# A change to a kernel

A Trainium2 kernel in raw Bass. Each change is traced through the code before it is run; then its result is given, and at the end why.

## The inputs

From the reference program:

~~~python
kernel_name = 'mk_perceiver_d2_seqx_r4_96bbb4'
~~~

The reference program's inputs, by name, type and shape:

~~~text
x: float32 [8, 64, 256]
ctx_768: float32 [8, 1601, 192]
L0_xattn_Wq: float32 [256, 512]
L0_xattn_Wk: float32 [192, 512]
L0_xattn_Wv: float32 [192, 512]
L0_xattn_Wout: float32 [512, 256]
L0_xattn_bout: float32 [256]
L0_attn_P_Q: float32 [256, 256]
L0_attn_P_K: float32 [256, 256]
L0_attn_P_V: float32 [256, 256]
L0_attn_P_O: float32 [256, 256]
L0_ffn_w1: float32 [256, 1024]
L0_ffn_b1: float32 [1024]
L0_ffn_w2: float32 [1024, 256]
L0_ffn_b2: float32 [256]
L1_xattn_Wq: float32 [256, 1024]
L1_xattn_Wk: float32 [192, 1024]
L1_xattn_Wv: float32 [192, 1024]
L1_xattn_Wo: float32 [1024, 256]
L1_xattn_bo: float32 [256]
L1_attn_w_qkv: float32 [768, 256]
L1_attn_b_qkv: float32 [768]
L1_attn_ln_gamma: float32 [256]
L1_attn_ln_beta: float32 [256]
L1_ffn_gate_w: float32 [256, 64]
L1_ffn_shared_gate_w: float32 [256, 1]
L1_ffn_shared_gate_up_w: float32 [256, 1024]
L1_ffn_shared_down_w: float32 [512, 256]
L1_ffn_expert_gate_up_w: float32 [64, 256, 256]
L1_ffn_expert_down_w: float32 [64, 128, 256]
~~~

## The kernel

This version passes the check below. Parts that the changes do not touch are left out, as marked.

~~~python
from contextlib import ExitStack
import numpy as np
import concourse.bass as bass
from concourse import mybir
F32 = mybir.dt.float32
F16 = mybir.dt.float16
BF16 = mybir.dt.bfloat16
ALU = mybir.AluOpType
ACT = mybir.ActivationFunctionType
AXX = mybir.AxisListType.X
P = 128
B, S, D = 8, 64, 256
T = B * S
NT = T // P
NK = 1601
CD = 192
C0, C1 = 128, 64
KT = (NK + P - 1) // P
KL = NK - (KT - 1) * P
NH = 16
DK = D // NH
FF = 1024
E, IE, ISH = 64, 128, 512
TOPK, CAPACITY = 8, 128
EPS = 1e-5
ROUND = 1.5 * 2.0 ** 23
PHASES = 6
def rope_tables():
    freq = np.float32(10000.0) ** (-np.arange(0, DK, 2, dtype=np.float32) / np.float32(DK))
    ang = np.arange(S, dtype=np.float32)[:, None] * freq.astype(np.float32)[None, :]
    cos, sin = np.cos(ang).astype(np.float32), np.sin(ang).astype(np.float32)
    c = np.zeros((DK, S), np.float32)
    s = np.zeros((DK, S), np.float32)
    c[0::2], c[1::2] = cos.T, cos.T
    s[0::2], s[1::2] = -sin.T, sin.T
    return np.tile(c, (P // DK, 1)), np.tile(s, (P // DK, 1))
def perceiver(nc, a, out):
    with ExitStack() as ctx:
        def sb(name, floats, dt=F32):
            return ctx.enter_context(nc.sbuf_tensor(name, [P, floats], dt))
        def sem(name):
            return ctx.enter_context(nc.semaphore(name))
        X_ = sb("X", NT * D)
        X = X_[:, :].rearrange("p (t d) -> p t d", t=NT)
        xnT_ = sb("xnT", 2 * T)
        xnT = xnT_[:, :].rearrange("p (k n) -> p k n", k=2)
        QA = sb("QA", 8 * B * P)
        QB = sb("QB", 8 * B * P)
        A = sb("A", 8 * T)
        CX = sb("CX", 2 * 3 * 1602, F16)
        CR = sb("CR", 2 * KT * 386, F16)
# ... lines 52 to 55 left out
        PT = sb("PT", 2 * KT * P, F16)
        On = sb("On", CD)
        WVO = sb("WVO", 4096)
        WQK = sb("WQK", 4096)
# ... lines 60 to 64 left out
        mask16 = sb("mask16", S, BF16)
        one16 = sb("one16", P, BF16)
        small = sb("small", 512)
        PS = ctx.enter_context(nc.psum_tensor("PS", [P, 8, 512], F32))
        XN = Pr[:, 0:NT * D].rearrange("p (t d) -> p t d", t=NT)
        stats = small[:, 0:24].rearrange("p (t s) -> p t s", t=NT)
        mv = small[:, 24:32].rearrange("p (t s) -> p t s", t=NT)
        std = small[:, 32:36]
        rstd = small[:, 36:40]
        bias_x0, bias_f, bias_x1 = (bias_rows[:, i * D:(i + 1) * D] for i in range(3))
        eps_c = small[:, 40:41]
        nmax = small[:, 42:44]
        rden = small[:, 44:45]
        b1_c = small[:, 48:56]
        gel0 = small[:, 56:57]
        gel1 = small[:, 57:58]
        s_ident = sem("s_ident")
        s_const = sem("s_const")
        s_x = sem("s_x")
        s_memset = sem("s_memset")
        vch = sem("vch")
        ach = sem("ach")
        gch = sem("gch")
        count = {"v": 0, "a": 0, "g": 0}
        def vlink(eng, ins):
            count["v"] += 1
            ins.then_inc(vch, 1)
            eng.wait_ge(vch, count["v"])
        def glink(eng, ins):
            count["g"] += 1
            ins.then_inc(gch, 1)
            eng.wait_ge(gch, count["g"])
        LN = {k: sem(f"ln_{k}") for k in ("var", "std", "xn", "T", "xnT")}
        NORMS = {n: (NT * (i + (i > 4)), NT * i) for i, n in enumerate(("l0x", "l0a", "l0f", "l1x", "l1a", "l1m"))}
        def ln_steps(rounds):
            return [[(k, n - k) for k in range(rounds + 1) if 0 <= n - k < NT] for n in range(NT + rounds)]
        def ln_variance_count(rounds):
            order = [kt for step in ln_steps(rounds) for kt in step if kt[0] < rounds]
            return {kt: n + 1 for n, kt in enumerate(order)}
        def ln_vector(v, n, finish=None, affine=None):
            z, (before, _) = LN, NORMS[n]
            rounds = 2 if affine else 1
            count_of = ln_variance_count(rounds)
            def moments(t, src):
                vlink(v, v.bn_stats(stats[:, t, :], src))
                v.bn_aggr(mv[:, t, :], stats[:, t, :]).then_inc(z["var"], 1)
            for k, t in [kt for step in ln_steps(rounds) for kt in step]:
                if k == 0:
                    if finish:
# ... lines 114 to 122 left out
                elif affine:
# ... lines 124 to 127 left out
                    v.scalar_tensor_tensor(out=XN[:, t, :], in0=XN[:, t, :], scalar=rstd[:, t:t + 1], in1=beta,
                                           op0=ALU.mult, op1=ALU.add).then_inc(z["xn"], 1)
                else:
                    v.tensor_scalar(XN[:, t, :], X[:, t, :], mv[:, t, 0:1], rstd[:, t:t + 1],
                                    ALU.subtract, ALU.mult).then_inc(z["xn"], 1)
        def ln_scalar(s, n, rounds=1):
            z, (before, tiles) = LN, NORMS[n]
            count_of = ln_variance_count(rounds)
            def store(t):
                s.wait_ge(z["T"], tiles + t + 1)
                s.copy(xnT[:, :, t * P:(t + 1) * P],
                       PS[:, 6 + t % 2, 0:2 * P].rearrange("p (k n) -> p k n", k=2)).then_inc(z["xnT"], 1)
            for m, step in enumerate(ln_steps(rounds)):
                for k, t in step:
                    if k < rounds:
                        s.wait_ge(z["var"], before + count_of[k, t])
                        s.activation(std[:, t:t + 1], mv[:, t, 1:2], ACT.Sqrt, bias=eps_c).then_inc(z["std"], 1)
                if m > rounds:
                    store(m - rounds - 1)
            store(NT - 1)
        def ln_tensor(pe, n):
            z, tiles = LN, NORMS[n][1]
            if n == "l0x":
                pe.wait_ge(s_ident, 16)
            for t in range(NT):
                pe.wait_ge(z["xn"], tiles + t + 1)
                if t >= 2:
                    pe.wait_ge(z["xnT"], tiles + t - 1)
                for k in range(2):
                    i = pe.transpose(PS[:, 6 + t % 2, k * P:(k + 1) * P], XN[:, t, k * P:(k + 1) * P], ident[:, :])
                i.then_inc(z["T"], 1)
            pe.wait_ge(z["xnT"], tiles + NT)
        class Cross:
            def __init__(self, n, heads, g0):
# ... lines 162 to 202 left out
        def raw_loads(sp, L, batches):
            for b in batches:
                g = L.g0 + b
                if g:
                    sp.wait_ge(L.prep if b else L0.prep, 3 * (b or B))
                sp.dma_start(raw0[:, 0:NK], a["ctxT"][b, 0:C0, :]).then_inc(L.raw, 16)
                sp.dma_start(raw1[0:C1, 0:NK], a["ctxT"][b, C0:CD, :]).then_inc(L.raw, 16)
                sp.dma_start(raw1[C1:P, 0:NK], a["ctxT"][b, C0:CD, :]).then_inc(L.raw, 16)
                sp.dma_start(rawR[:, 0:(KT - 1) * CD].rearrange("p (t c) -> p t c", c=CD),
                             a["ctx"][b, 0:(KT - 1) * P, :].rearrange("(t p) c -> p t c", p=P)).then_inc(L.raw, 16)
                sp.dma_start(rawR[0:KL, (KT - 1) * CD:], a["ctx"][b, (KT - 1) * P:, :]).then_inc(L.raw, 16)
        def cx_of(par):
            return CX[:, par * 3 * 1602:(par + 1) * 3 * 1602].rearrange("p (s n) -> p s n", s=3)
        def cr_of(par):
            return CR[:, par * KT * 386:(par + 1) * KT * 386].rearrange("p (t n) -> p t n", t=KT)
        def context_head(v, L, b, par, n):
# ... lines 219 to 231 left out
            i.then_inc(L.cast, 1)
        def context_rests(g_, L, batches):
            for b in batches:
                cx, cr = cx_of((L.g0 + b) % 2), cr_of((L.g0 + b) % 2)
                if b or L.g0:
                    g_.wait_ge(L.prep if b else L0.prep, 3 * (b or B))
                g_.wait_ge(L.cast, 3 * b + 1)
                g_.tensor_tensor(cx[:, 1, 0:NK], raw0[:, 0:NK], cx[:, 0, 0:NK], ALU.subtract).then_inc(L.prep, 1)
                g_.wait_ge(L.prep, 3 * b + 1)
                g_.wait_ge(L.cast, 3 * b + 2)
                g_.tensor_tensor(cx[C1:P, 2, 0:NK], raw1[C1:P, 0:NK], cx[C1:P, 2, 0:NK], ALU.subtract)\
                    .then_inc(L.prep, 1)
                g_.wait_ge(L.prep, 3 * b + 2)
                g_.wait_ge(L.cast, 3 * b + 3)
                g_.tensor_tensor(cr[:, :, CD + 1:2 * CD + 1], rawR[:, :].rearrange("p (t c) -> p t c", c=CD),
                                 cr[:, :, 0:CD], ALU.subtract).then_inc(L.prep, 1)
        def queries_tensor(pe, L):
            pe.wait_ge(L.wqk, 48)
# ... lines 250 to 266 left out
        def queries_scalar(s, L):
            for j in range(L.np):
                s.wait_ge(L.q, j + 1)
                s.activation(L.xq[:, j, :], PS[:, j % 2, :], ACT.Copy, scale=0.125).then_inc(L.qT, 1)
            for h in range(L.heads):
                for c, q6 in ((0, L.qa6), (1, L.qb6)):
                    s.wait_ge(L.w, 2 * h + c + 1)
                    s.copy(q6[:, :, h // 2, 0, h % 2, :],
                           PS[:, 2 + 2 * (h % 2) + c, :].rearrange("p (b q) -> p b q", b=B)).then_inc(L.wA, 1)
        def queries_vector(v, L):
            for h in range(L.heads):
                for c, q6 in ((0, L.qa6), (1, L.qb6)):
                    v.wait_ge(L.wA, 2 * h + c + 1)
                    v.tensor_tensor(q6[:, :, h // 2, 1, h % 2, :],
                                    PS[:, 2 + 2 * (h % 2) + c, :].rearrange("p (b q) -> p b q", b=B),
                                    q6[:, :, h // 2, 0, h % 2, :], ALU.subtract).then_inc(L.wV, 1)
        CH = [(0, 512), (512, 512), (1024, 512), (1536, NK - 1536)]
        PSf = PS[:, :, :].rearrange("p b n -> p (b n)")
        scores_ps = PSf[:, 0:NK]
        pv_ps = PS[:, 7, 0:2 * CD + 1]
        HGR = [(0, 4, 4, 0), (4, 8, 5, 0), (8, 12, 6, 0), (12, 13, 4, 256)]
        PASSES = 5
# ... lines 289 to 303 left out
        def transposes(pe, L, u, parity, k):
            pr = Pr[:, parity * 1602:parity * 1602 + NK]
            lo, hi, bank, col = HGR[k]
            for t in range(lo, hi):
                w = min(P, NK - t * P)
                i = pe.transpose(PS[0:w, bank, col + (t - lo) * P:col + (t - lo + 1) * P],
                                 pr[:, t * P:t * P + w], ident[:, :])
            i.then_inc(L.tr, 1)
        def turn_result(pe, L, u):
            pe.wait_ge(L.on, u + 1)
            pe.transpose(PS[:, 4, 0:P], On[:, 0:C0], ident[:, :])
            pe.transpose(PS[0:C1, 4, P:2 * P], On[:, C0:CD], ident[:, :]).then_inc(L.otr, 1)
        pt = PT[:, :].rearrange("p (s t q) -> p s t q", s=2, t=KT)
        def attend(pe, L, u, par, k):
            cr = cr_of(par)
            lo, hi, _, _ = HGR[k]
            pe.wait_ge(L.rest, 4 * u + k + 1)
            for t in range(lo, hi):
                w = min(P, NK - t * P)
                pe.matmul(pv_ps, pt[0:w, 0, t, :], cr[0:w, t, 0:2 * CD + 1], start=(t == 0), stop=False)
                i = pe.matmul(pv_ps[:, 0:CD + 1], pt[0:w, 1, t, :], cr[0:w, t, 0:CD + 1],
                              start=False, stop=(t == KT - 1))
            if k == 3:
                i.then_inc(L.pv, 1)
        def turn_most(pe, L, u, parity, prev):
            if prev:
                pe.wait_ge(L.rest, 4 * u)
                pe.wait_ge(L.oT, u - 1)
            pe.wait_ge(L.exp, 2 * u + 1)
            transposes(pe, L, u, parity, 0)
            transposes(pe, L, u, parity, 1)
            pe.wait_ge(L.exp, 2 * u + 2)
            transposes(pe, L, u, parity, 2)
        def turn_last(pe, L, u, parity, prev):
            pe.wait_ge(L.rest, 4 * u + 1)
            if prev:
                turn_result(pe, L, u - 1)
            transposes(pe, L, u, parity, 3)
        def unit_scalar_exp(s, L, u, parity):
            s.wait_ge(L.nmax, u + 1)
            if not isinstance(u, int) or u > 1:
                s.wait_ge(L.tr, 4 * (u - 1))
            for lo, hi in ((0, 1024), (1024, NK)):
                s.activation(Pr[:, parity * 1602 + lo:parity * 1602 + hi], PSf[:, lo:hi], ACT.Exp,
                             bias=nmax[:, parity:parity + 1]).then_inc(L.exp, 1)
        def unit_scalar_heads(s, L, u):
            if not isinstance(u, int) or u > 0:
                s.wait_ge(L.pv, u)
            for k, (lo, hi, bank, col) in enumerate(HGR):
                s.wait_ge(L.tr, 4 * u + k + 1)
                w = P if k < 3 else KL
                s.copy(pt[0:w, 0, lo:hi, :], PS[0:w, bank, col:col + (hi - lo) * P].rearrange("p (t q) -> p t q", q=P))\
                    .then_inc(L.head, 1)
        def unit_vector_max(v, L, u, parity):
            v.wait_ge(L.scores, u + 1)
            v.tensor_reduce(nmax[:, parity:parity + 1], scores_ps, AXX, ALU.max, negate=True).then_inc(L.nmax, 1)
        def unit_vector_rests(v, L, u):
            for k, (lo, hi, bank, col) in enumerate(HGR):
                v.wait_ge(L.head, 4 * u + k + 1)
                w = P if k < 3 else KL
                v.tensor_tensor(pt[0:w, 1, lo:hi, :], PS[0:w, bank, col:col + (hi - lo) * P].rearrange("p (t q) -> p t q", q=P),
                                pt[0:w, 0, lo:hi, :], ALU.subtract).then_inc(L.rest, 1)
        def store_result(v, L, u):
            v.wait_ge(L.otr, u + 1)
            v.tensor_copy(L.oa[:, u, :], PS[:, 4, 0:P])
            v.tensor_copy(L.ob[:, u, :], PS[0:C1, 4, P:2 * P]).then_inc(L.oT, 1)
        def normalise(v, L, u):
            v.wait_ge(L.pv, u + 1)
            v.reciprocal(rden, pv_ps[:, CD:CD + 1]).then_inc(L.yx, 1)
            if not isinstance(u, int) or u > 0:
                v.wait_ge(L.otr, u)
            v.wait_ge(L.yx, 2 * u + 1)
            v.tensor_scalar(On[:, :], pv_ps[:, CD + 1:], rden, None, ALU.mult).then_inc(L.yx, 1)
            v.wait_ge(L.yx, 2 * u + 2)
            v.scalar_tensor_tensor(out=On[:, :], in0=pv_ps[:, 0:CD], scalar=rden, in1=On[:, :],
                                   op0=ALU.mult, op1=ALU.add).then_inc(L.on, 1)
        PAIRS = B // 2
        def over_batch_pairs(eng, first, body):
            with eng.Fori(first, PAIRS - 1) as i:
                body(i * 2, False)
            body(B - 2, True)
# ... lines 385 to 409 left out
        def units_scalar(s, L):
            n = L.np
            unit_scalar_exp(s, L, 0, 0)
            def pair(b, last):
                for s_ in range(2 * n):
                    u = b * n + s_
                    unit_scalar_heads(s, L, u)
                    if s_ < 2 * n - 1 or not last:
                        unit_scalar_exp(s, L, u + 1, (s_ + 1) % 2)
            pair(0, False)
            over_batch_pairs(s, 1, pair)
# ... lines 421 to 458 left out
        def project_scalar(s, L):
            for j in range(L.np):
                s.wait_ge(L.av, j + 1)
                s.copy(L.xq[:, j, :], PS[:, j % 2, :]).then_inc(L.ao, 1)
        def project_vector(v, L):
            v.wait_ge(L.bias, 16)
            row_ = bias_x1 if L.g0 else bias_x0
            for t in range(NT):
                i = v.tensor_tensor(X[:, t, :], X[:, t, :], row_, ALU.add)
            vlink(v, i)
        def project_finish(L):
            def finish(v, t):
                v.wait_ge(L.y, t + 1)
                return v.tensor_tensor(X[:, t, :], PS[:, 2 + t, 0:D], X[:, t, :], ALU.add)
            return finish
# ... lines 474 to 477 left out
        def cross_loads_qk(sp, L, w):
            sp.dma_start(L.wq, w["wq"].rearrange("(k p) n -> p k n", p=P)).then_inc(L.wqk, 16)
            wk = w["wkT"].rearrange("(j p) c -> p j c", p=P)
            sp.dma_start(L.wk[:, :, 0:CD], wk).then_inc(L.wqk, 16)
            sp.dma_start(L.wk[:, :, CD:256], wk[:, :, C0:CD]).then_inc(L.wqk, 16)
        def cross_loads_vo(sp, L, w):
            sp.dma_start(L.wv[:, 0, :], w["wv"][0:C0, :]).then_inc(L.wvo, 16)
            sp.dma_start(L.wv[0:C1, 1, :], w["wv"][C0:CD, :]).then_inc(L.wvo, 16)
            sp.dma_start(L.wo, w["wo"].rearrange("(j p) n -> p j n", p=P)).then_inc(L.wvo, 16)
        QT = A[:, 0:2 * T].rearrange("p (f n) -> p f n", f=2)
        KB = A[:, 2 * T:6 * T].rearrange("p (f e n) -> p f e n", f=2, e=2)
        OT = A[:, 6 * T:8 * T].rearrange("p (f n) -> p f n", f=2)
# ... lines 490 to 495 left out
        NG = 8
# ... lines 497 to 518 left out
        WA = QA[:, 4096:4096 + 6 * 512].rearrange("p (w k n) -> p w k n", w=6, k=2)
        WB = WQK[:, 0:6 * D].rearrange("p (k w n) -> p w k n", k=2, w=3)
        SA = Self("l0a", True, WA)
        SB = Self("l1a", False, WB)
# ... lines 523 to 525 left out
        def block_of(n):
            return blk[:, (n + 2) % 6, :]
# ... lines 528 to 551 left out
            def attend_of(n):
                f, g = n // 4, n % 4
                pe.wait_ge(L.te, n + 1)
                if n == 0:
                    pe.wait_ge(L.ve, 8)
                for b in range(B):
                    i = pe.matmul(PS[32 * g:32 * g + 32, 6 + f, b * S:(b + 1) * S],
                                  Vb[:, b, f * P + 32 * g:f * P + 32 * g + 32],
                                  PTs[:, g, b // 2, (b % 2) * S:(b % 2 + 1) * S], start=True, stop=True)
                i.then_inc(L.o, 1)
# ... lines 562 to 602 left out
        def self_scalar(s, L):
            for f in range(2):
# ... lines 605 to 609 left out
                else:
                    s.wait_ge(L.p, 2 * f + 1)
                    s.wait_ge(L.wl, 32)
                    s.activation(QT[:, f, :], PS[:, 4 + 2 * f, :], ACT.Identity, bias=b_c[:, f:f + 1]).then_inc(L.qt, 1)
            def exponentials(n):
                s.wait_ge(L.m, n + 1)
                s.activation(block_of(n), block_of(n), ACT.Exp, scale=0.25).then_inc(L.ex, 1)
            def store_turned(n):
                s.wait_ge(L.t, n + 1)
                if n >= 4:
                    s.wait_ge(L.o, n - 3)
                s.copy(PTs[:, n % 4, :, :], PS[:, 4 + n % 2, :].rearrange("p (t q) -> p t q", t=NT)).then_inc(L.te, 1)
            def store_output(f):
                s.wait_ge(L.o, 4 * f + 4)
                if L.rope:
                    s.copy(OT[:, f, :], PS[:, 6 + f, :]).then_inc(L.oe, 1)
                else:
                    s.activation(OT[:, f, :], PS[:, 6 + f, :], ACT.Identity, bias=b_c[:, 4 + f:5 + f]).then_inc(L.oe, 1)
            for n in range(4):
                exponentials(n)
# ... lines 630 to 647 left out
        def by_batch(ap):
            return ap.rearrange("p (b q) -> p b q", b=B)
        def over(ap, shape, axis):
            return ap.unsqueeze(axis).to_broadcast(shape)
        PARTS = ((0, 1), (2, 3), (4, 5), (0, 1))
        def self_vector(v, L):
            if L.rope:
# ... lines 655 to 657 left out
                for n in range(4):
                    if n == 3:
                        v.wait_ge(L.sum, 1)
                    for i, table in enumerate((cosT, sinT)):
                        v.wait_ge(L.p, 2 * n + i + 1)
                        v.tensor_tensor(by_batch(blk[:, PARTS[n][i], :]), by_batch(PS[:, 2 * n + i, :]),
                                        over(table[:, :], [P, B, S], 1), ALU.mult).then_inc(L.pe, 1)
            else:
                v.wait_ge(L.wl, 32)
# ... lines 667 to 669 left out
                for f in range(2):
                    v.wait_ge(L.p, 2 * f + 2)
                    for e in range(2):
                        v.tensor_scalar(KB[:, f, e, :], PS[:, 5 + 2 * f, :], eo[:, e:e + 1], b_eo[:, e, f:f + 1],
                                        ALU.mult, ALU.add).then_inc(L.kb, 1)
            def less_maxima(n):
                sc = PS[:, n % 4, :].rearrange("p (h k) -> p h k", k=S)
                v.wait_ge(L.s, n + 1)
                vlink(v, v.tensor_reduce(smx[:, n % 4, :], sc, AXX, ALU.max))
                if L.rope and n == 2:
                    v.wait_ge(L.sum, 3)
                if n >= 6:
                    v.wait_ge(L.t, n - 5)
                v.tensor_tensor(block_of(n).rearrange("p (h k) -> p h k", k=S), sc,
                                over(smx[:, n % 4, :], [P, 8, S], 2), ALU.subtract).then_inc(L.m, 1)
            def sums(n):
                v.wait_ge(L.ex, n + 1)
                if n >= 4:
                    v.wait_ge(L.pn, n - 3)
                vlink(v, v.tensor_reduce(ssm[:, n % 4, :], block_of(n).rearrange("p (h k) -> p h k", k=S), AXX, ALU.add))
                v.reciprocal(ssm[:, n % 4, :], ssm[:, n % 4, :]).then_inc(L.rs, 1)
            for n in range(NG + 1):
                if n < NG:
                    less_maxima(n)
                if n:
                    sums(n - 1)
        def self_gpsimd(g, L, cross):
            g.wait_ge(cross.av, cross.np)
            g.memset(Vb_, 0.0).then_inc(L.vz, 1)
            if L.rope:
                for n in range(4):
                    g.wait_ge(L.pe, 2 * n + 2)
                    one, two = (blk[:, i, :] for i in PARTS[n])
                    i = g.tensor_tensor(one if n % 2 else QT[:, n // 2, :], one, two, ALU.add)
                    i.then_inc(L.sum, 1)
            for n in range(NG):
                g.wait_ge(L.rs, n + 1)
                p3 = block_of(n).rearrange("p (h k) -> p h k", k=S)
                g.tensor_tensor(p3, p3, over(ssm[:, n % 4, :], [P, 8, S], 2), ALU.mult).then_inc(L.pn, 1)
        def self_finish(L):
            def finish(v, t):
                v.wait_ge(L.y, t + 1)
                return v.tensor_tensor(X[:, t, :], PS[:, t, 0:D], X[:, t, :], ALU.add)
            return finish
        W1 = QB[:, 4096:6144].rearrange("p (k n) -> p k n", k=2)
        W2 = QB[:, 6144:8192].rearrange("p (f n) -> p f n", f=8)
        NF = FF // P
        fb = QA[:, 0:8 * T].rearrange("p (i n) -> p i n", i=8)
        for k in ("f_w", "f_bias", "f_b1", "f_h", "f_a", "f_v", "f_g", "f_n", "f_u", "f_o"):
            LN[k] = sem(k)
        STEP = ROUND * 64
        def ffn_tensor(pe):
            pe.wait_ge(LN["f_w"], 48)
            def up(f):
                if f >= 2:
                    pe.wait_ge(LN["f_a"], f - 1)
                for k in range(2):
                    i = pe.matmul(PS[:, f % 2, :], W1[:, k, f * P:(f + 1) * P], xnT[:, k, :],
                                  start=(k == 0), stop=(k == 1))
                i.then_inc(LN["f_h"], 1)
            up(0)
            for f in range(NF):
                if f + 1 < NF:
                    up(f + 1)
                pe.wait_ge(LN["f_n"], f + 1)
                for t in range(NT):
                    i = pe.matmul(PS[:, 2 + t, 0:D], fb[:, 6 + f % 2, t * P:(t + 1) * P], W2[:, f, :],
                                  start=(f == 0), stop=(f == NF - 1))
                i.then_inc(LN["f_u"], 1)
        def ffn_scalar(s):
            s.wait_ge(LN["f_b1"], 1)
            for f in range(NF):
                s.wait_ge(LN["f_h"], f + 1)
                if f >= 1:
                    s.wait_ge(LN["f_n"], f)
                s.activation(fb[:, 0, :], PS[:, f % 2, :], ACT.Identity, bias=b1_c[:, f:f + 1], scale=256.0)\
                    .then_inc(LN["f_a"], 1)
                s.wait_ge(LN["f_v"], f + 1)
                s.activation(fb[:, 3, :], fb[:, 2, :], ACT.Gelu, bias=gel0, scale=2.0 ** -8)
                s.activation(fb[:, 4, :], fb[:, 2, :], ACT.Gelu, bias=gel1, scale=2.0 ** -8).then_inc(LN["f_g"], 1)
        def ffn_vector(v):
            v.wait_ge(LN["f_w"], 48)
            v.tensor_scalar(b1_c, b1_c, 256.0, None, ALU.mult).then_inc(LN["f_b1"], 1)
            v.wait_ge(LN["f_bias"], 16)
            vlink(v, v.tensor_scalar(bias_f, bias_f, 256.0, None, ALU.mult))
            for f in range(NF):
                v.wait_ge(LN["f_a"], f + 1)
                vlink(v, v.tensor_scalar(fb[:, 0, :], fb[:, 0, :], ROUND, ROUND, ALU.add, ALU.subtract))
                vlink(v, v.tensor_scalar(fb[:, 1, :], fb[:, 0, :], -1024.0, 1024.0, ALU.max, ALU.min))
                v.tensor_scalar(fb[:, 2, :], fb[:, 1, :], -31.5, STEP, ALU.add, ALU.add).then_inc(LN["f_v"], 1)
                v.wait_ge(LN["f_v"], f + 1)
                vlink(v, v.scalar_tensor_tensor(out=fb[:, 1, :], in0=fb[:, 2, :], scalar=STEP, in1=fb[:, 1, :],
                                                op0=ALU.subtract, op1=ALU.subtract))
                v.wait_ge(LN["f_g"], f + 1)
                vlink(v, v.tensor_tensor(fb[:, 4, :], fb[:, 3, :], fb[:, 4, :], ALU.subtract))
                vlink(v, v.scalar_tensor_tensor(out=fb[:, 4, :], in0=fb[:, 4, :], scalar=4.0, in1=fb[:, 1, :],
                                                op0=ALU.mult, op1=ALU.mult))
                vlink(v, v.scalar_tensor_tensor(out=fb[:, 4, :], in0=fb[:, 3, :], scalar=256.0, in1=fb[:, 4, :],
                                                op0=ALU.mult, op1=ALU.add))
                vlink(v, v.tensor_scalar(fb[:, 4, :], fb[:, 4, :], ROUND, ROUND + 1024.0, ALU.add, ALU.subtract))
                if f >= 2:
                    v.wait_ge(LN["f_u"], f - 1)
                v.scalar_tensor_tensor(out=fb[:, 6 + f % 2, :], in0=fb[:, 0, :], scalar=1024.0, in1=fb[:, 4, :],
                                       op0=ALU.max, op1=ALU.add).then_inc(LN["f_n"], 1)
        def ffn_finish(v, t):
            v.wait_ge(LN["f_u"], NF)
            z = fb[:, 0, 0:D]
            vlink(v, v.tensor_tensor(z, PS[:, 2 + t, 0:D], bias_f, ALU.add))
            vlink(v, v.tensor_scalar(z, z, ROUND, ROUND, ALU.add, ALU.subtract))
            return v.scalar_tensor_tensor(out=X[:, t, :], in0=z, scalar=1.0 / 256, in1=X[:, t, :],
                                          op0=ALU.mult, op1=ALU.add)
        NS = 8
        slot = QA[:, 0:NS * 768].rearrange("p (s w) -> p s w", s=NS)
        wsh = WQK[:, 1536:3584].rearrange("p (k n) -> p k n", k=2)
        wdn = rawR[:, 0:4 * D].rearrange("p (c n) -> p c n", c=4)
        wrt = rawR[:, 1024:1024 + 2 * 65].rearrange("p (k n) -> p k n", k=2)
        tri = rawR[:, 1280:1280 + 2 * P].rearrange("p (i n) -> p i n", i=2)
        hsh = QB[:, 1024:1024 + 4 * T].rearrange("p (c n) -> p c n", c=4)
        sg = QB[:, 3072:3072 + 2 * T].rearrange("p (i n) -> p i n", i=2)
        wthl = QB[:, 4096:4096 + NT * E].bitcast(F16).rearrange("p (t e s) -> p t e s", t=NT, s=2)
        posm = QB[:, 4352:4352 + NT * E].rearrange("p (t e) -> p t e", t=NT)
        xh = PT[:, 0:NT * D].rearrange("p (t d) -> p t d", t=NT)
        xl = PT[:, NT * D:2 * NT * D].rearrange("p (t d) -> p t d", t=NT)
        iota = rawR[:, 1536:1600].bitcast(F16)
        id16 = rawR[:, 1600:1664].bitcast(F16)
        hf = rawR[:, 1664:1920].rearrange("p (i n) -> p i n", i=2)
        oh = raw0[:, 0:512].bitcast(F16).rearrange("p (i t n) -> p i t n", i=2, t=NT)
        oht = raw0[:, 512:1536].bitcast(F16).rearrange("p (i n) -> p i n", i=4)
        xg = raw1[:, 0:512].bitcast(F16).rearrange("p (i s k n) -> p i s k n", i=2, s=2, k=2)
        sl = raw1[:, 512:768].rearrange("p (i n) -> p i n", i=2)
        hh = raw1[:, 768:1024].bitcast(F16).rearrange("p (i s n) -> p i s n", i=2, s=2)
# ... lines 801 to 857 left out
        def router_scalar(s):
            s.wait_ge(LN["m_rm"], 1)
            for t in range(NT):
                i = s.activation(lg[:, t, :], PS[:, 0, t * P:t * P + E], ACT.Exp, bias=rm[:, t:t + 1])
            i.then_inc(LN["m_re"], 1)
            s.activation(sgm, PS[:, 0, :].rearrange("p (t e) -> p t e", t=NT)[:, :, E], ACT.Sigmoid)\
                .then_inc(LN["m_re"], 1)
            for c in range(4):
                s.wait_ge(LN["m_sh"], c + 1)
                if c >= 2:
                    s.wait_ge(LN["m_hs"], c - 1)
                s.activation(sg[:, c % 2, :], PS[:, 2, :], ACT.Silu).then_inc(LN["m_sg"], 1)
        def router_vector(v):
            v.wait_ge(LN["m_r"], 1)
            lp = PS[:, 0, :].rearrange("p (t e) -> p t e", t=NT)[:, :, 0:E]
            v.tensor_reduce(rm, lp, AXX, ALU.max, negate=True).then_inc(LN["m_rm"], 1)
            v.tensor_copy(xh, XN).then_inc(LN["m_xh"], 1)
            for c in range(4):
                v.wait_ge(LN["m_sg"], c + 1)
                v.tensor_tensor(hsh[:, c, :], PS[:, 3, :], sg[:, c % 2, :], ALU.mult).then_inc(LN["m_hs"], 1)
            v.wait_ge(LN["m_re"], 1)
            vlink(v, v.tensor_reduce(rs, lg, AXX, ALU.add))
# ... lines 880 to 886 left out
            vlink(v, i)
            v.tensor_scalar(sel, sel, 0.0, None, ALU.is_lt).then_inc(LN["m_sel"], 1)
            vlink(v, v.tensor_reduce(rs, top, AXX, ALU.add))
            vlink(v, v.reciprocal(rs, rs))
# ... lines 891 to 897 left out
            vlink(v, v.scalar_tensor_tensor(out=posm, in0=pos, scalar=1.0, in1=sel, op0=ALU.add, op1=ALU.mult))
            v.tensor_scalar(posm, posm, -1.0, None, ALU.add).then_inc(LN["m_wt"], 1)
            vlink(v, v.tensor_tensor(wt, wt, sel, ALU.mult))
            vlink(v, v.tensor_copy(wthl[:, :, :, 0], wt))
            v.tensor_tensor(wthl[:, :, :, 1], wt, wthl[:, :, :, 0], ALU.subtract).then_inc(LN["m_wt"], 1)
            v.wait_ge(LN["m_re"], 2)
            for t in range(NT):
                v.wait_ge(LN["m_ys"], t + 1)
                v.scalar_tensor_tensor(out=X[:, t, :], in0=PS[:, 4 + t, 0:D], scalar=sgm[:, t:t + 1], in1=X[:, t, :],
                                       op0=ALU.mult, op1=ALU.add).then_inc(LN["m_yd"], 1)
        def after(eng, sm, n):
            if not isinstance(n, int) or n > 0:
                eng.wait_ge(sm, n)
# ... lines 911 to 928 left out
        def expert_gate_up(pe, e, n):
            w = wh[:, n % 4, :, 0:512].rearrange("p s (k f) -> p s k f", k=2)
            after(pe, e_xg, e + 1)
            after(pe, e_split, e + 1)
            after(pe, e_hf, e - 1)
            for h in range(2):
                for n_, (a_, b_, k) in enumerate([(a_, b_, k) for a_, b_ in ((0, 0), (0, 1), (1, 0)) for k in range(2)]):
                    i = pe.matmul(PS[:, 2 + n % 2, h * P:(h + 1) * P], w[:, a_, k, h * P:(h + 1) * P],
                                  xg[:, n % 2, b_, k, :], start=(n_ == 0), stop=(n_ == 5))
            i.then_inc(e_gu, 1)
        def expert_down(pe, e, n):
            after(pe, e_hl, e + 1)
            after(pe, e_ol, e)
            for n_, (a_, b_) in enumerate(((0, 0), (0, 1), (1, 0))):
                i = pe.matmul(PS[:, 5, 0:D], hh[:, n % 2, a_, :], wh[:, n % 4, b_, 512:768],
                              start=(n_ == 0), stop=(n_ == 2))
            i.then_inc(e_out, 1)
        def expert_combine(pe, e, n):
            after(pe, e_ol, e + 1)
            for t in range(NT):
                for m in range(2):
                    i = pe.matmul(PS[:, 6 + t // 2, (t % 2) * D:(t % 2 + 1) * D], oht[:, n % 4, t * P:(t + 1) * P],
                                  oo[:, n % 2, m, :], start=(isinstance(e, int) and e == 0 and t % 2 == 0 and m == 0),
                                  stop=(isinstance(e, int) and e == E - 1), skip_group_check=True)
            i.then_inc(e_comb, 1)
        def experts(eng, step):
            for e in range(-3, NS):
                step(e, e % NS)
            with eng.Fori(1, E // NS - 1) as c:
                for n in range(NS):
                    step(c * NS + n, n)
            for n in range(NS):
                step(E - NS + n, n)
        def is_expert(e):
            return not isinstance(e, int) or 0 <= e < E
# ... lines 964 to 967 left out
            def step(e, n):
                if is_expert(e + 1):
                    expert_gate_up(pe, e + 1, (n + 1) % NS)
                if is_expert(e):
                    expert_down(pe, e, n)
                if is_expert(e + 2):
                    expert_turn_and_gather(pe, e + 2, (n + 2) % NS)
                if is_expert(e - 1):
                    expert_combine(pe, e - 1, (n - 1) % NS)
            experts(pe, step)
            expert_combine(pe, E - 1, NS - 1)
        def experts_scalar(s):
            s.wait_ge(LN["m_xl"], 1)
            def step(e, n):
# ... lines 982 to 991 left out
                if is_expert(e + 3):
                    k = (n + 3) % NS
                    c = (e + 3 - k) // NS if isinstance(e, int) else None
                    s.wait_ge(e_w[k], 32 * (c + 1) if c is not None else (e + (3 - k + NS)) * (32 // NS))
                    after(s, e_out, e)
                    s.copy(wh[:, (n + 3) % 4, 0, :], slot[:, k, :]).then_inc(e_cast, 1)
# ... lines 998 to 1002 left out
        def experts_vector(v):
            def step(e, n):
                if is_expert(e + 1):
                    m = (n + 1) % 2
                    after(v, e_silu, e + 2)
                    after(v, e_hl, e)
                    v.tensor_tensor(hf[:, m, :], PS[:, 2 + m, P:2 * P], sl[:, m, :], ALU.mult).then_inc(e_hf, 1)
                    after(v, e_out, e)
                    after(v, e_hf, e + 2)
                    v.tensor_copy(hh[:, m, 0, :], hf[:, m, :]).then_inc(e_hh, 1)
                    after(v, e_hh, e + 2)
                    v.tensor_tensor(hh[:, m, 1, :], hf[:, m, :], hh[:, m, 0, :], ALU.subtract).then_inc(e_hl, 1)
                if is_expert(e):
                    after(v, e_ohi, e + 1)
                    v.scalar_tensor_tensor(out=oo[:, n % 2, 1, :], in0=PS[:, 5, 0:D], scalar=wsl[:, n % 4:n % 4 + 1],
                                           in1=oo[:, n % 2, 0, :], op0=ALU.mult, op1=ALU.subtract).then_inc(e_ol, 1)
                if is_expert(e + 2):
                    k = (n + 2) % 4
# ... lines 1021 to 1036 left out
        def experts_gpsimd(g):
            g.wait_ge(LN["m_xh"], 1)
            g.tensor_tensor(xl, XN, xh, ALU.subtract).then_inc(LN["m_xl"], 1)
            g.wait_ge(LN["m_xl"], 1)
            def step(e, n):
                if is_expert(e + 3):
                    after(g, e_cast, e + 4)
                    after(g, e_split, e + 3)
                    g.tensor_tensor(wh[:, (n + 3) % 4, 1, :], slot[:, (n + 3) % NS, :], wh[:, (n + 3) % 4, 0, :],
                                    ALU.subtract).then_inc(e_split, 1)
            experts(g, step)
        def experts_sync(sp):
            def load(e, n):
                after(sp, e_split, e - NS + 1)
                gu = a["L1_ffn_expert_gate_up_w"]
                dn = a["L1_ffn_expert_down_w"]
                ge = gu[bass.ds(e, 1)] if not isinstance(e, int) else gu[e:e + 1]
                de = dn[bass.ds(e, 1)] if not isinstance(e, int) else dn[e:e + 1]
                sp.dma_start(slot[:, n, 0:512].rearrange("p (k f) -> p k f", k=2),
                             ge.rearrange("o (k p) f -> p (o k) f", p=P)).then_inc(e_w[n], 16)
                sp.dma_start(slot[:, n, 512:768], de.rearrange("o p f -> p (o f)")).then_inc(e_w[n], 16)
# ... lines 1058 to 1067 left out
        def row(ap):
            return ap.rearrange("(o n) -> o n", o=1).to_broadcast([P, D])
        @block.sync
        def _(sp):
# ... lines 1072 to 1082 left out
            cross_loads_vo(sp, L0, w0)
            sp.dma_start(bias_x0, row(a["L0_xattn_bout"])).then_inc(L0.bias, 16)
            sp.dma_start(bias_f, row(a["L0_ffn_b2"])).then_inc(LN["f_bias"], 16)
            sp.dma_start(bias_x1, row(a["L1_xattn_bo"])).then_inc(L1.bias, 16)
            for n, k in enumerate(("PQT", "PQsT", "PKT", "PKsT", "PVT", "POT")):
                sp.dma_start(WA[:, n, :, :], a["L0_attn_" + k].rearrange("(k p) n -> p k n", p=P)).then_inc(SA.wl, 16)
            sp.dma_start(W1, a["L0_ffn_w1"].rearrange("(k p) n -> p k n", p=P)).then_inc(LN["f_w"], 16)
            sp.dma_start(W2, a["L0_ffn_w2"].rearrange("(f p) n -> p f n", p=P)).then_inc(LN["f_w"], 16)
            sp.dma_start(b1_c, a["L0_ffn_b1_cols"]).then_inc(LN["f_w"], 16)
            sp.dma_start(b_c, a["L1_attn_b_cols"]).then_inc(SB.wl, 16)
            if PHASES > 3:
# ... lines 1094 to 1109 left out
                    sp.dma_start(wdn, a["L1_ffn_shared_down_w"].rearrange("(c p) n -> p c n", p=P)).then_inc(LN["m_w"], 16)
                    sp.dma_start(wrt, a["L1_ffn_gates"].rearrange("(k p) n -> p k n", p=P)).then_inc(LN["m_w"], 16)
                    sp.dma_start(iota, a["iota16"]).then_inc(LN["m_w"], 16)
                    sp.dma_start(id16, a["id16"]).then_inc(LN["m_w"], 16)
                    sp.dma_start(tri, a["tri"].rearrange("p (i n) -> p i n", i=2)).then_inc(LN["m_w"], 16)
                sp.wait_ge(L1.pv, B * L1.np)
                sp.wait_ge(L1.rest, 4 * B * L1.np)
                sp.dma_start(gam, row(a["L1_attn_ln_gamma"])).then_inc(s_gb, 16)
                sp.dma_start(bet, row(a["L1_attn_ln_beta"])).then_inc(s_gb, 16)
            if PHASES > 5:
                sp.wait_ge(L1.av, L1.np)
                experts_sync(sp)
            sp.wait_ge(x_done, NT)
            sp.dma_start(out.rearrange("(t p) d -> p t d", p=P), X).then_inc(s_out, 16)
            sp.wait_ge(s_out, 16)
        @block.gpsimd
        def _(g):
            g.memset(CR[:, :].rearrange("p (t n) -> p t n", n=386)[:, :, CD:CD + 1], 1.0).then_inc(s_memset, 1)
            g.memset(rawR[:, (KT - 1) * CD:], 0.0).then_inc(s_memset, 1)
            context_rests(g, L0, range(B))
            if PHASES > 3:
                context_rests(g, L1, [0])
            if PHASES > 1:
                self_gpsimd(g, SA, L0)
            if PHASES > 3:
                context_rests(g, L1, range(1, B))
            if PHASES > 4:
                self_gpsimd(g, SB, L1)
            if PHASES > 5:
                experts_gpsimd(g)
        @block.scalar
        def _(s):
            s.wait_ge(s_memset, 5)
            for n in range(PHASES):
                ln_scalar(s, ("l0x", "l0a", "l0f", "l1x", "l1a", "l1m")[n], 2 if n == 4 else 1)
                if n in (0, 3):
                    L = (L0, L1)[n // 3]
                    queries_scalar(s, L)
                    units_scalar(s, L)
                    project_scalar(s, L)
                elif n in (1, 4):
                    self_scalar(s, (SA, SB)[n // 3])
                elif n == 2:
                    ffn_scalar(s)
                else:
                    router_scalar(s)
                    experts_scalar(s)
        @block.vector
        def _(v):
            v.memset(eps_c, EPS).then_inc(s_memset, 1)
            v.memset(gel0, -STEP / 256).then_inc(s_memset, 1)
            v.memset(gel1, -STEP / 256 + 0.25).then_inc(s_memset, 1)
            v.wait_ge(s_x, 16)
            finish = None
            for n in range(PHASES):
                ln_vector(v, ("l0x", "l0a", "l0f", "l1x", "l1a", "l1m")[n], finish, (gam, bet, s_gb) if n == 4 else None)
                if n in (0, 3):
                    L = (L0, L1)[n // 3]
# ... lines 1168 to 1187 left out
        def _(pe):
            for n in range(PHASES):
                ln_tensor(pe, ("l0x", "l0a", "l0f", "l1x", "l1a", "l1m")[n])
                if n in (0, 3):
                    L = (L0, L1)[n // 3]
# ... lines 1193 to 1202 left out
def kernel(**inputs):
# ... lines 1204 to 1237 left out
    a = {k: nc.dram_tensor(k + "_dram", v.shape, mybir.dt.from_np(v.dtype), kind="ExternalInput").ap() for k, v in arrays.items()}
    out = nc.dram_tensor("out_dram", (T, D), F32, kind="ExternalOutput").ap()
# ... lines 1240 to 1243 left out
~~~

## The check

Each version is built for the chip and then run in the instruction-level simulator with its race detector on. The run must end, and the outputs must be finite and agree with the reference within bounds. A version can fail by a data race, a semaphore race, a deadlock, NaN or inf, wrong values, a read of memory that it has not written, or a refusal by the build. The simulator fills memory that was never written with NaN and refuses most reads of bytes that still belong to an earlier tile. The race detector takes semaphore waits and drains, with what follows from them, as order. Queue order serves between TensorE's matmuls and transposes, except in the row-tile case below; on another engine it does not order a compute instruction's write after an earlier compute instruction's read, whatever the distance. It also counts as data races, when nothing orders them, two engines on one PSUM bank and 32-partition quadrant, reads included; two matmuls from different row tiles of one tiling mode into one bank and quadrant; and two Pool instructions in which different Q7 cores both read or both write the same 16 partitions, the cores being counted from each operand's start partition. A wait on an engine's compute instruction covers its earlier compute instructions. Most reads of SBUF or PSUM bytes last written under another tensor's name are refused, padding included.

## Change 1, to the kernel above

~~~diff
--- before.py
+++ after.py
@@ -86,6 +86,10 @@
         ach = sem("ach")
         gch = sem("gch")
         count = {"v": 0, "a": 0, "g": 0}
+        def vmark(ins):
+            count["v"] += 1
+            ins.then_inc(vch, 1)
+            return count["v"]
         def vlink(eng, ins):
             count["v"] += 1
             ins.then_inc(vch, 1)
@@ -714,66 +718,97 @@
         W1 = QB[:, 4096:6144].rearrange("p (k n) -> p k n", k=2)
         W2 = QB[:, 6144:8192].rearrange("p (f n) -> p f n", f=8)
         NF = FF // P
-        fb = QA[:, 0:8 * T].rearrange("p (i n) -> p i n", i=8)
-        for k in ("f_w", "f_bias", "f_b1", "f_h", "f_a", "f_v", "f_g", "f_n", "f_u", "f_o"):
+        fbuf = QA[:, 0:16 * T].rearrange("p (q i n) -> p q i n", q=2, i=8)
+        F_N, F_C, F_B, F_G0, F_G1, F_D, F_Y, F_O = range(8)
+        def fb(f, i):
+            return fbuf[:, f % 2, i, :]
+        for k in ("f_w", "f_bias", "f_b1", "f_h", "f_a", "f_v", "f_g", "f_d", "f_y", "f_x", "f_n", "f_u", "f_o"):
             LN[k] = sem(k)
         STEP = ROUND * 64
         def ffn_tensor(pe):
             pe.wait_ge(LN["f_w"], 48)
             def up(f):
-                if f >= 2:
-                    pe.wait_ge(LN["f_a"], f - 1)
+                if f >= 4:
+                    pe.wait_ge(LN["f_a"], f - 3)
                 for k in range(2):
-                    i = pe.matmul(PS[:, f % 2, :], W1[:, k, f * P:(f + 1) * P], xnT[:, k, :],
+                    i = pe.matmul(PS[:, (0, 1, 6, 7)[f % 4], :], W1[:, k, f * P:(f + 1) * P], xnT[:, k, :],
                                   start=(k == 0), stop=(k == 1))
                 i.then_inc(LN["f_h"], 1)
-            up(0)
+            for f in range(NF + 2):
+                if f < NF:
+                    up(f)
+                if f >= 2:
+                    c = f - 2
+                    pe.wait_ge(LN["f_n"], c + 1)
+                    for t in range(NT):
+                        i = pe.matmul(PS[:, 2 + t, 0:D], fb(c, F_O)[:, t * P:(t + 1) * P], W2[:, c, :],
+                                      start=(c == 0), stop=(c == NF - 1))
+                    i.then_inc(LN["f_u"], 1)
+        def ffn_scalar(s):
+            s.wait_ge(LN["f_b1"], 1)
+            def hidden(f):
+                s.wait_ge(LN["f_h"], f + 1)
+                if f >= 2:
+                    s.wait_ge(LN["f_n"], f - 1)
+                s.activation(fb(f, F_N), PS[:, (0, 1, 6, 7)[f % 4], :], ACT.Identity, bias=b1_c[:, f:f + 1], scale=256.0)\
+                    .then_inc(LN["f_a"], 1)
+            hidden(0)
             for f in range(NF):
                 if f + 1 < NF:
-                    up(f + 1)
-                pe.wait_ge(LN["f_n"], f + 1)
-                for t in range(NT):
-                    i = pe.matmul(PS[:, 2 + t, 0:D], fb[:, 6 + f % 2, t * P:(t + 1) * P], W2[:, f, :],
-                                  start=(f == 0), stop=(f == NF - 1))
-                i.then_inc(LN["f_u"], 1)
-        def ffn_scalar(s):
-            s.wait_ge(LN["f_b1"], 1)
-            for f in range(NF):
-                s.wait_ge(LN["f_h"], f + 1)
-                if f >= 1:
-                    s.wait_ge(LN["f_n"], f)
-                s.activation(fb[:, 0, :], PS[:, f % 2, :], ACT.Identity, bias=b1_c[:, f:f + 1], scale=256.0)\
-                    .then_inc(LN["f_a"], 1)
+                    hidden(f + 1)
                 s.wait_ge(LN["f_v"], f + 1)
-                s.activation(fb[:, 3, :], fb[:, 2, :], ACT.Gelu, bias=gel0, scale=2.0 ** -8)
-                s.activation(fb[:, 4, :], fb[:, 2, :], ACT.Gelu, bias=gel1, scale=2.0 ** -8).then_inc(LN["f_g"], 1)
+                s.activation(fb(f, F_G0), fb(f, F_B), ACT.Gelu, bias=gel0, scale=2.0 ** -8)
+                s.activation(fb(f, F_G1), fb(f, F_B), ACT.Gelu, bias=gel1, scale=2.0 ** -8).then_inc(LN["f_g"], 1)
         def ffn_vector(v):
             v.wait_ge(LN["f_w"], 48)
             v.tensor_scalar(b1_c, b1_c, 256.0, None, ALU.mult).then_inc(LN["f_b1"], 1)
             v.wait_ge(LN["f_bias"], 16)
             vlink(v, v.tensor_scalar(bias_f, bias_f, 256.0, None, ALU.mult))
-            for f in range(NF):
-                v.wait_ge(LN["f_a"], f + 1)
-                vlink(v, v.tensor_scalar(fb[:, 0, :], fb[:, 0, :], ROUND, ROUND, ALU.add, ALU.subtract))
-                vlink(v, v.tensor_scalar(fb[:, 1, :], fb[:, 0, :], -1024.0, 1024.0, ALU.max, ALU.min))
-                v.tensor_scalar(fb[:, 2, :], fb[:, 1, :], -31.5, STEP, ALU.add, ALU.add).then_inc(LN["f_v"], 1)
-                v.wait_ge(LN["f_v"], f + 1)
-                vlink(v, v.scalar_tensor_tensor(out=fb[:, 1, :], in0=fb[:, 2, :], scalar=STEP, in1=fb[:, 1, :],
-                                                op0=ALU.subtract, op1=ALU.subtract))
-                v.wait_ge(LN["f_g"], f + 1)
-                vlink(v, v.tensor_tensor(fb[:, 4, :], fb[:, 3, :], fb[:, 4, :], ALU.subtract))
-                vlink(v, v.scalar_tensor_tensor(out=fb[:, 4, :], in0=fb[:, 4, :], scalar=4.0, in1=fb[:, 1, :],
-                                                op0=ALU.mult, op1=ALU.mult))
-                vlink(v, v.scalar_tensor_tensor(out=fb[:, 4, :], in0=fb[:, 3, :], scalar=256.0, in1=fb[:, 4, :],
-                                                op0=ALU.mult, op1=ALU.add))
-                vlink(v, v.tensor_scalar(fb[:, 4, :], fb[:, 4, :], ROUND, ROUND + 1024.0, ALU.add, ALU.subtract))
-                if f >= 2:
-                    v.wait_ge(LN["f_u"], f - 1)
-                v.scalar_tensor_tensor(out=fb[:, 6 + f % 2, :], in0=fb[:, 0, :], scalar=1024.0, in1=fb[:, 4, :],
-                                       op0=ALU.max, op1=ALU.add).then_inc(LN["f_n"], 1)
+            for f in range(NF + 1):
+                g = f - 1
+                if f < NF:
+                    v.wait_ge(LN["f_a"], f + 1)
+                    rounded = vmark(v.tensor_scalar(fb(f, F_N), fb(f, F_N), ROUND, ROUND, ALU.add, ALU.subtract))
+                if g >= 0:
+                    v.wait_ge(LN["f_d"], g + 1)
+                    product = vmark(v.scalar_tensor_tensor(out=fb(g, F_D), in0=fb(g, F_D), scalar=4.0,
+                                                           in1=fb(g, F_C), op0=ALU.mult, op1=ALU.mult))
+                if f < NF:
+                    v.wait_ge(vch, rounded)
+                    clamped = vmark(v.tensor_scalar(fb(f, F_C), fb(f, F_N), -1024.0, 1024.0, ALU.max, ALU.min))
+                if g >= 0:
+                    v.wait_ge(vch, product)
+                    total = vmark(v.scalar_tensor_tensor(out=fb(g, F_Y), in0=fb(g, F_G0), scalar=256.0,
+                                                         in1=fb(g, F_D), op0=ALU.mult, op1=ALU.add))
+                if f < NF:
+                    v.wait_ge(vch, clamped)
+                    v.tensor_scalar(fb(f, F_B), fb(f, F_C), -31.5, STEP, ALU.add, ALU.add).then_inc(LN["f_v"], 1)
+                if g >= 0:
+                    v.wait_ge(vch, total)
+                    v.tensor_scalar(fb(g, F_Y), fb(g, F_Y), ROUND, ROUND + 1024.0, ALU.add, ALU.subtract)\
+                        .then_inc(LN["f_y"], 1)
+                if f < NF:
+                    v.wait_ge(LN["f_v"], f + 1)
+                    vmark(v.scalar_tensor_tensor(out=fb(f, F_C), in0=fb(f, F_B), scalar=STEP, in1=fb(f, F_C),
+                                                 op0=ALU.subtract, op1=ALU.subtract))
+                    way = count["v"]
+                    v.wait_ge(vch, way)
+        def ffn_gpsimd(g_):
+            for f in range(NF + 1):
+                if f < NF:
+                    g_.wait_ge(LN["f_g"], f + 1)
+                    g_.tensor_tensor(fb(f, F_D), fb(f, F_G0), fb(f, F_G1), ALU.subtract).then_inc(LN["f_d"], 1)
+                if f:
+                    c = f - 1
+                    g_.wait_ge(LN["f_y"], c + 1)
+                    if c >= 2:
+                        g_.wait_ge(LN["f_u"], c - 1)
+                    g_.tensor_scalar(fb(c, F_O), fb(c, F_N), 1024.0, None, ALU.max).then_inc(LN["f_x"], 1)
+                    g_.wait_ge(LN["f_x"], c + 1)
+                    g_.tensor_tensor(fb(c, F_O), fb(c, F_O), fb(c, F_Y), ALU.add).then_inc(LN["f_n"], 1)
         def ffn_finish(v, t):
             v.wait_ge(LN["f_u"], NF)
-            z = fb[:, 0, 0:D]
+            z = fb(0, t)[:, 0:D]
             vlink(v, v.tensor_tensor(z, PS[:, 2 + t, 0:D], bias_f, ALU.add))
             vlink(v, v.tensor_scalar(z, z, ROUND, ROUND, ALU.add, ALU.subtract))
             return v.scalar_tensor_tensor(out=X[:, t, :], in0=z, scalar=1.0 / 256, in1=X[:, t, :],
@@ -1131,6 +1166,8 @@
                 context_rests(g, L1, [0])
             if PHASES > 1:
                 self_gpsimd(g, SA, L0)
+            if PHASES > 2:
+                ffn_gpsimd(g)
             if PHASES > 3:
                 context_rests(g, L1, range(1, B))
             if PHASES > 4:
~~~

### Trace

1. The hunks, in order.
 - `vmark` is added: it increments `vch` and returns the count, with no wait.
 - `fb` becomes a function over `fbuf = QA[:, 0:16 * T]`, two parities of eight [P, 512] planes. Semaphores `f_d`, `f_y`, `f_x` are added.
 - `ffn_tensor`: `up` uses PSUM banks 0, 1, 6, 7; its wait becomes `f_a >= f - 3`; the down matmuls trail `up` by two.
 - `ffn_scalar`: `hidden(f)` is issued one block ahead, with a wait on `f_n >= f - 1`.
 - `ffn_vector`: two blocks are interleaved, with `vmark` counts.
 - `ffn_gpsimd` is new: the Gelu difference into `F_D`, the max and final sum into `F_O`.
 - `ffn_finish`: `z` becomes `fb(0, t)[:, 0:D]`.
 - The gpsimd block calls `ffn_gpsimd(g)` between `self_gpsimd(g, SA, L0)` and the later `context_rests`.

2. Space and names. 16 * T is 8192 floats and `QA` has 8 * 8 * 128 = 8192, so the view ends exactly at the end. `F_N..F_O` come from `range(8)`, matching the eight planes. No tensor is added; three semaphores are. Closed.

3. Does parity 1, `QA[4096:8192]`, collide with `WA` at `QA[4096:7168]`? The first writer there is `hidden(1)`, after `f_h >= 2`. That count comes from `up(1)`, which follows `self_tensor` and `ln_tensor` on TensorE. The Trainium skill's tensor engine page states that matmuls complete in program order, so the matmuls that used `WA` are finished. The `WA` load itself precedes them through `SA.wl`, in partly omitted code. Closed as far as printed.

4. PSUM banks 6 and 7. Did the layer norm transposes release them before `up(2)` and `up(3)`? `ln_tensor` ends with `pe.wait_ge(z["xnT"], tiles + NT)`, and that count is put on the scalar copies out of banks 6 and 7. Banks 0 to 3 were read by `self_finish`, which each tile's `xn` follows, and `ln_tensor` waits for `xn`. `up(4)` reuses bank 0 after `f_a >= 1`, the read of block 0; `up(7)` reuses bank 7 after `f_a >= 4`, the read of block 3. Closed by these counts.

5. Operands of the new Pool instructions. `tensor_tensor` and `tensor_scalar` take only `fb` planes, all in SBUF, so the rule that GpSimd cannot touch PSUM is met. Every operand spans all 128 partitions from partition 0, so each core stays on its own partitions. `F_D` has `F_G0` and `F_G1` written before `f_g`, since the second Gelu's increment covers the first. Closed.

6. Vector, first trips.
 - f=0: wait `f_a >= 1`, round `F_N`, wait `rounded`, write `F_C`, wait `clamped`, write `F_B` with `f_v` = 1, wait, rewrite `F_C`, wait `way`.
 - f=1: wait `f_a >= 2`, round block 1; wait `f_d >= 1`, product for block 0; clamp block 1; total for block 0; `F_B` of block 1 gives `f_v` = 2; the rounded total gives `f_y` = 1.
 Each dependent pair has a `vch` or `f_v` wait between. The product's read of `F_C` follows the previous trip's `v.wait_ge(vch, way)`. No unordered pair on these trips.

7. Arithmetic. The old expression max(`fb[0]`, 1024) + `fb[4]` is now split into `F_O = max(F_N, 1024)` and `F_O + F_Y`. The remaining operations keep their constants and order. Values would be preserved if the loop runs.

8. TensorE, first trips. f=0: `up(0)`; f=1: `up(1)`; f=2: `up(2)`, giving `f_h` = 3 with no wait among them. Then c=0 needs `f_n >= 1`. TensorE stands there until the first `f_n`.

9. Scalar, first trips, in queue order.
 - `hidden(0)`: `f_h >= 1`, gives `f_a` = 1.
 - loop f=0: `hidden(1)` needs `f_h >= 2`, no `f_n`, gives `f_a` = 2. Then `f_v >= 1`, two Gelus, `f_g` = 1.
 - loop f=1: `hidden(2)` comes first. It needs `f_h >= 3`, which is met, and, as f >= 2, `s.wait_ge(LN["f_n"], f - 1)`, that is `f_n >= 1`. Only after it come `f_v >= 2` and the Gelus that give `f_g` = 2.

10. Who makes `f_n` = 1? Only the last line of `ffn_gpsimd` with c = 0, reached at its f = 1. Pool in queue order:
 - f=0: wait `f_g >= 1`, difference, `f_d` = 1. `if f:` is false.
 - f=1: `if f < NF` holds, so `g_.wait_ge(LN["f_g"], f + 1)` asks for `f_g >= 2` first. The output of block 0 comes after it.

11. Suspicion: does this close a cycle? Pool stands at `f_g >= 2` with `f_n` at 0. Scalar stands at `f_n >= 1` with `f_g` at 1. The Gelus of block 1 lie behind Scalar's wait, and block 0's sum lies behind Pool's. Each engine's own stream issues in order, so a later instruction cannot overtake a wait. No other line increments `f_g` or `f_n`: the diff has one `then_inc` for each.

12. Could the counts start higher? Both semaphores are new per kernel, and the FFN phase runs once (`n == 2`), so both begin at 0. Vector at f=2 waits for `f_a >= 3`, which `hidden(2)` would supply, so it stands too; TensorE stands at `f_n >= 1`. All four stop.

13. Remaining places, were the loop to run. `ffn_finish` uses `fb(0, t)` for t = 0..3, the planes `F_N`, `F_C`, `F_B`, `F_G0` of parity 0; `f_u >= 8` would put their last readers before it. The reuse `c >= 2` of `F_O` waits for `f_u >= c - 1`, the down matmuls of block c - 2. Neither is reached.

14. Forecast. The buffer views, banks and Vector links hold on the trips that run. The mutual wait in steps 9 to 11 depends on no timing: Scalar needs block 0's `f_n` before block 1's Gelus, while Pool needs block 1's Gelus before block 0's `f_n`. The run is expected to stop in the first FFN with Scalar, Pool, Vector and TensorE all waiting, with no earlier race in the printed lines.

Verdict before the run: it deadlocks (chance of passing: 2 in 100).

### Result

The version deadlocked.

~~~text
DeadlockException: Deadlock detected!
simulate(): machine quiescent with 57 timeline(s) still parked — deadlock:
  core 0 I-1269: parked on SemWait { wait: SyncWait { sync_type: semaphore, id: 213, ant_name: Some("f_n"), wait_mode: sem_ge_imm, wait_value: Some(1), wait_reg: None }, receive_overhead_ns: 8 }
  core 0 I-146: parked on SemWait { wait: SyncWait { sync_type: semaphore, id: 161, ant_name: Some("l1x_prep"), wait_mode: sem_ge_imm, wait_value: Some(6), wait_reg: None }, receive_overhead_ns: 0 }
  core 0 I-3717: parked on SemWait { wait: SyncWait { sync_type: semaphore, id: 207, ant_name: Some("f_a"), wait_mode: sem_ge_imm, wait_value: Some(3), wait_reg: None }, receive_overhead_ns: 7 }
[cut]
~~~

## Trying a fix

Steps 9 to 11 found it: the message's wait for `f_n` at 1 is the one that `hidden(2)` and the first down matmuls need. Pool must finish block c before waiting for the next `f_g`. Reordering `ffn_gpsimd` keeps the early `hidden(f + 1)`, its guard and both buffers.

~~~diff
--- before.py
+++ after.py
@@ -796,7 +796,4 @@
         def ffn_gpsimd(g_):
             for f in range(NF + 1):
-                if f < NF:
-                    g_.wait_ge(LN["f_g"], f + 1)
-                    g_.tensor_tensor(fb(f, F_D), fb(f, F_G0), fb(f, F_G1), ALU.subtract).then_inc(LN["f_d"], 1)
                 if f:
                     c = f - 1
@@ -807,4 +804,7 @@
                     g_.wait_ge(LN["f_x"], c + 1)
                     g_.tensor_tensor(fb(c, F_O), fb(c, F_O), fb(c, F_Y), ALU.add).then_inc(LN["f_n"], 1)
+                if f < NF:
+                    g_.wait_ge(LN["f_g"], f + 1)
+                    g_.tensor_tensor(fb(f, F_D), fb(f, F_G0), fb(f, F_G1), ALU.subtract).then_inc(LN["f_d"], 1)
         def ffn_finish(v, t):
             v.wait_ge(LN["f_u"], NF)
~~~

Block 0's `f_y` needs only `f_a` at 2 and `f_d` at 1, both available before `f_g` reaches 2. Pool can then raise `f_n`, releasing `hidden(2)`; the same order holds for every later block, and `f_u` at c - 1 needs only older sums. No count or space changes. The reuse of all eight planes appears ordered. The remaining risk is a fault the stop hid, such as an omitted user of the upper half of `QA`. Chance of passing: 86 in 100.

The patched version passed the check.

The run confirms that moving the sum ahead of the difference lets every phase end without a race; the patched version was not run on a chip. The patch cures the fault. It gives up little: for blocks 1 to 6 `hidden(f + 1)` already puts block f's Gelus behind block f-1's sum, so only block 7's difference is newly held. "Pool must finish block c" is too strong: calling `hidden(f + 1)` after block f's Gelus would also break the cycle.

## Why change 1 failed

A wait may not stand in a queue ahead of work that the wait itself depends on. The Trainium skill's page on debugging hangs names an unsatisfiable set of semaphore waits as a usual cause, so a chip would hang too. Before the change, Scalar's `s.wait_ge(LN["f_n"], f)` came after block f-1's Gelus, and no Pool wait stood between them and that block's `f_n`.

The trace in hindsight. The forecast was right, and steps 9 to 11 decided it. Step 12's forecast that Vector stands at `f_a >= 3` is borne out by I-3717: `up(6)` asks for the same count, but TensorE stops before it. I-1269 fits either wait for `f_n >= 1`, step 8's or step 9's, as the message names no engine. Step 3 rested partly on left-out lines of `self_tensor`, and step 4 partly on those of `ln_vector`. Step 13's reuse checks were not reached in the failing version; the patched version ran through those places and passed.

To carry over. When one engine issues the next block's producer ahead of this block's work and another engine trails by a block, write out each queue's waits through the first reuse of each buffer: a buffer-reuse wait placed before work that the buffer's consumer needs closes a cycle.
